# Group-norm attention, 7x7 depthwise convolution, layer norm and GELU MLP

A Trainium2 kernel in raw Bass, and a series of changes to it. Each change is traced through the code, then its result is given.

The kernel normalises two images by groups, projects them to q, k and v, runs T = 16 attention heads in NT = 8 steps each, and then does the output projection, residual, depthwise convolution, layer norm and MLP. For each head the tensor engine computes `scores`, whose row maxima come from the vector engine AHEAD = 13 steps early. The maxima are turned and stored as extra rows of `qs`, so that `scores_t` yields shifted scores, which the scalar engine exponentiates into PR = 4 slots of `pr` and `times_v` multiplies by the values. Three PSUM banks in `BANKS` rotate over score halves, turned tiles and finishing products, and `free` waits for the reader of the use three places back. All order between engines and DMAs comes from explicit semaphores, many of them made by `S(...)`.

## The inputs

The reference program's inputs, by name, type and shape:

~~~text
x: float32 [2, 128, 32, 32]
L0_conv_Wq: float32 [8, 16, 16]
L0_conv_bq: float32 [8, 16]
L0_conv_Wk: float32 [8, 16, 16]
L0_conv_bk: float32 [8, 16]
L0_conv_Wv: float32 [8, 16, 16]
L0_conv_bv: float32 [8, 16]
L0_conv_Wp: float32 [8, 16, 16]
L0_conv_bp: float32 [8, 16]
L1_conv_conv_w: float32 [128, 1, 7, 7]
L1_conv_conv_b: float32 [128]
L1_conv_ln_g: float32 [128]
L1_conv_ln_b: float32 [128]
L1_conv_w1: float32 [128, 512]
L1_conv_b1: float32 [512]
L1_conv_w2: float32 [512, 128]
L1_conv_b2: float32 [128]
~~~

## The kernel

This version passes the check below. Parts that the changes do not touch are left out, as marked.

~~~python
from contextlib import ExitStack
import concourse.bass as bass
from concourse import mybir
F32 = mybir.dt.float32
BF16 = mybir.dt.bfloat16
F32R = mybir.dt.float32r
ACT = mybir.ActivationFunctionType
ALU = mybir.AluOpType
AX = mybir.AxisListType
P = 128
B = 2
HEADS, D = 8, 16
SIDE = 32
N = SIDE * SIDE
T = B * HEADS
NT = N // P
HALF = N // 2
PARTS = 2
TERMS = 3
STACK = TERMS * D
ROWS = STACK + PARTS
GROUP_ROWS = 64
CELLS = 3
Q_ORDER = (0, 0, 1)
K_ORDER = (0, 1, 0)
SCALE = float(D) ** -0.5
VW = 32
PR = 4
KS = 7
PAD = KS // 2
WIDE = SIDE + 2 * PAD
PADDED = WIDE * WIDE
SHIFTS = 4
CG = P // SHIFTS
GROUPS = P // CG
SPAN = 2
TAPS = GROUPS * KS * SPAN
HID = 4 * P
FC = HID // P
PE_RUNS = (7, 10)
DVE_TAPS = (12, 14)
PE_TAPS = tuple(n // SPAN * KS + n % SPAN * SHIFTS for n in PE_RUNS)
PE_ROWS = tuple(-(-n // SPAN) for n in PE_RUNS)
POOL_TAPS = KS * KS - PE_TAPS[0] - DVE_TAPS[0]
PIECES = ((0, 0, N), (1, 0, HALF), (1, HALF, N))
OUTPUTS = PIECES[:-1] + ((1, HALF, HALF + N // 4), (1, HALF + N // 4, N))
SPLIT = tuple(max(SIDE // 2, SIDE // 2 + n - 1 - PAD) for n in PE_ROWS)
TOP = tuple(n + PAD for n in SPLIT)
GN_EPS = 1e-5
LN_EPS = 1e-6
(C_GROUP, C_WQ, C_WK) = range(0, 3 * P, P)
(V_BQ, V_BK, V_BP, V_CB, V_G, V_B, V_B2, V_B1) = range(3 * P, 3 * P + 8)
C_SOON = V_B1 + FC
(C_WV, C_WP, C_ID, C_CENTRE, C_MEAN, C_ONES, C_MASK) = range(C_SOON, C_SOON + 7 * P, P)
C_TAPS = C_MASK + CG
C_CONV = C_TAPS + TAPS
C_END = C_CONV + KS * KS
SUMS_INSIDE = 2 * (2 * KS - 2)
AHEAD = 2 * NT - 3
LATER = 2
UT_AT = 128
GN_AT = 384
TURN_AT = 4
BANKS = (4, 5, 7)
FINISH = {(HEADS, 6): ("oc", 0), (HEADS + 1, 0): ("oc", 1), (HEADS + 1, 2): ("proj", 0), (HEADS + 1, 6): ("proj", 1),
          (T - 2, 4): ("mean",), (T - 2, 6): ("var",)}
def uses_of_banks():
    uses = []
    for n in range(T * NT):
        t, j = divmod(n, NT)
        uses += [("half", n, c) for c in range(2)]
        if j == TURN_AT:
            uses.append(("turn", t))
        if (t, j) in FINISH:
            uses.append(FINISH[t, j])
    return uses
def rows_of(t):
    return t // 2 % 2 * GROUP_ROWS
def cell_of(t):
    return (t // 4 * 2 + t % 2) % CELLS * N
def last_in_cell(t):
    return max(s for s in range(t) if rows_of(s) == rows_of(t) and cell_of(s) == cell_of(t))
def build(nc, x, wpack, bvrow, ones3, w1, w2, out):
    pad_dram = nc.dram_tensor("pad_dram", (P, PADDED + SHIFTS), F32, kind="Internal").ap()
    uses = uses_of_banks()
    bank_of = {use: BANKS[n % len(BANKS)] for n, use in enumerate(uses)}
    previous = {use: uses[n - len(BANKS)] for n, use in enumerate(uses) if n >= len(BANKS)}
    with ExitStack() as ctx:
        def sb(name, shape, dt=F32):
            return ctx.enter_context(nc.sbuf_tensor(name, shape, dt))
        def sem(name):
            return ctx.enter_context(nc.semaphore(name))
# ... lines 93 to 96 left out
        bout = sb("bout", [P, 1])
        hl = sb("hl", [P, B, 2, PARTS, N], F32R)
        qs = sb("qs", [P, CELLS * N], F32R)
        ks = sb("ks", [P, CELLS * N], F32R)
        minus = sb("minus", [PARTS, N])
        yc2 = sb("yc2", [P, B, N])
# ... lines 103 to 134 left out
        ps = ctx.enter_context(nc.psum_tensor("ps", [P, 8, HALF], F32))
# ... lines 136 to 139 left out
        def bank(*use):
            return ps[:, bank_of[use], :]
        def mt_of(s):
            return (bank("turn", s - 1) if s else mi)[0:PARTS * NT, 0:P]
        def ut_of(t):
            return (bank("turn", t + 1) if t + 1 < T else mi)[:, UT_AT:UT_AT + 2 * P]
        def otp_of(t):
            return (us[:, t % 2, :] if t < T - 2 else ut_of(t)).rearrange("p (k q v) -> p q k v", q=4, v=VW)
# ... lines 148 to 165 left out
        def var_out(k):
            return sm[0][:, 0:quarter(k)] if k == 0 else pv[:, P * k:P * k + quarter(k)]
        def scale_out(k):
            return sm[0] if k == 0 else mi
        def quarter(k):
            return (PIECES[k][2] - PIECES[k][1]) // 4
        def tiles(k):
            return (PIECES[k][2] - PIECES[k][1]) // P
        def var_turned(k):
            return sm[0][:, HALF:HALF + NT] if k == 0 else pv[:, 3 * P + NT * k:3 * P + NT * k + tiles(k)]
# ... lines 176 to 179 left out
        ones = w[:, C_ONES:C_ONES + P]
        def vec(c, n=1):
            return w[:, c:c + n]
        def image(tile):
            return tile.rearrange("p (a c) -> p a c", c=SIDE)
        def window(k, tap):
            _, lo, hi = PIECES[k]
            dy, dx = tap // KS, tap % KS
            return xpad[:, 0:PADDED].rearrange("p (a c) -> p a c", c=WIDE)[
                :, lo // SIDE + dy:hi // SIDE + dy, dx:dx + SIDE]
        def weight(tap):
            return w[:, C_CONV + tap:C_CONV + tap + 1]
        made = {}
        def S(name, b=None):
            full = name if b is None else f"{name}_{b}"
            if full not in made:
                made[full] = sem(full)
            return made[full]
# ... lines 198 to 212 left out
        def gn_out(n, k):
            where = bank(("mean", "var")[k]) if n == B else mi
            return where[:, GN_AT + 2 * n + k:GN_AT + 2 * n + k + 1]
        def gn_half(v, n, c, source, *arrived):
            v.wait_ge(*arrived)
            nc.vector.bn_stats(gn_tiles[n][0][:, 6 * c:6 * c + 6],
                               source[:, c * HALF:(c + 1) * HALF]).then_inc(S("gn_stats"), 1)
        def gn_aggregate(v, n):
            v.wait_ge(S("gn_stats"), 2 * n + 2)
            nc.vector.bn_aggr(gn_tiles[n][1][:, :], gn_tiles[n][0][:, :]).then_inc(S("gn_chan"), 1)
        def gn_spread(v, n):
            _, chan, dev, spread, _, _, mean = gn_tiles[n]
            v.wait_ge(S("gn_mean"), n + 1)
            v.wait_ge(S("gn_chan"), n + 1)
            nc.vector.tensor_copy(mean[:, :], gn_out(n, 0)).then_inc(S("gn_mean2"), 1)
            v.wait_ge(S("gn_mean2"), n + 1)
            nc.vector.tensor_tensor(dev[:, :], chan[:, 0:1], mean[:, :], ALU.subtract).then_inc(S("gn_dev"), 1)
            v.wait_ge(S("gn_dev"), n + 1)
            nc.vector.scalar_tensor_tensor(out=spread[:, :], in0=dev[:, :], scalar=dev[:, 0:1], in1=chan[:, 1:2],
                                           op0=ALU.mult, op1=ALU.add).then_inc(S("gn_spread"), 1)
        def gn_vareps(v, n):
            v.wait_ge(S("gn_var"), n + 1)
            nc.vector.tensor_scalar(gn_tiles[n][4][:, :], gn_out(n, 1), GN_EPS, None, ALU.add)\
                .then_inc(S("gn_ve"), 1)
        def gn_shift(v, n):
            rs, mean = gn_tiles[n][5:7]
            v.wait_ge(S("gn_rstd"), n + 1)
            nc.vector.tensor_scalar(nshift[:, n - B:n - B + 1], mean[:, 0:1], rs[:, 0:1], -1.0, ALU.mult, ALU.mult)\
                .then_inc(S("gn_shift"), 1)
        def gn_apply(v, n, source, dest, done):
            rs, mean = gn_tiles[n][5:7]
            v.wait_ge(S("gn_rstd"), n + 1)
            nc.vector.tensor_scalar(dest, source, mean[:, 0:1], rs[:, 0:1],
                                    ALU.subtract, ALU.mult).then_inc(done, 1)
        def gn_pe_mean(t, n):
            t.wait_ge(S("gn_chan"), n + 1)
            nc.tensor.matmul(gn_out(n, 0), group, gn_tiles[n][1][:, 0:1], start=True, stop=True)\
                .then_inc(S("gn_mean"), 1)
        def gn_pe_var(t, n):
            t.wait_ge(S("gn_spread"), n + 1)
            nc.tensor.matmul(gn_out(n, 1), group, gn_tiles[n][3][:, :], start=True, stop=True)\
                .then_inc(S("gn_var"), 1)
        def gn_pool(g, n):
            ve, rs = gn_tiles[n][4:6]
            g.wait_ge(S("gn_ve"), n + 1)
            nc.gpsimd.tensor_tensor(rs[:, :], ve[:, :], power[:, 0:1], ALU.pow).then_inc(S("gn_rstd"), 1)
        def stack(queue, i, t, n, blocks=range(TERMS)):
            order, dst = ((Q_ORDER, qs), (K_ORDER, ks))[i]
            queue.wait_ge(S(f"part{i}{n}", t // HEADS), 2 - t // HEADS)
            h = t % HEADS
            for g in blocks:
                if order[g] == n:
                    queue.dma_start(
                        dst[rows_of(t) + g * D:rows_of(t) + (g + 1) * D, cell_of(t):cell_of(t) + N].bitcast(F32),
                        hl[h * D:(h + 1) * D, t // HEADS, i, n, :].bitcast(F32)).then_inc(S("stack", t), 16)
        inner = xpad[:, 0:PADDED].rearrange("p (a c) -> p a c", c=WIDE)[:, PAD:PAD + SIDE, PAD:PAD + SIDE]
        def x1_rows(b, lo, hi):
            return (image(x1[:, 0, :]) if b == 0 else inner)[:, lo // SIDE:hi // SIDE, :]
        def ends(b, h):
            return ((0, TOP[b] * WIDE), (TOP[b] * WIDE, (SIDE + PE_ROWS[b] - 1) * WIDE))[h]
        def fill_directly(queue, h, shifts):
            lo, hi = ends(1, h)
            queue.wait_ge(S("xpad", 1), h + 1)
            for half in range(2):
                queue.wait_ge(S(f"conv{half}", 0), 1)
            for s in shifts:
                for g in range(GROUPS):
                    queue.dma_start(xr[s * CG:(s + 1) * CG, g, lo:hi], xpad[g * CG:(g + 1) * CG, lo + s:hi + s])\
                        .then_inc(S(f"rep{h}", 1), 16)
        @block.sync
        def _(sp):
            for c in range(2):
                cols = slice(c * HALF, (c + 1) * HALF)
                sp.dma_start(xs[:, 0, cols], x[0][:, cols]).then_inc(S(f"x_half{c}"), 16)
            sp.dma_start(w[:, 0:C_SOON], wpack[:, 0:C_SOON]).then_inc(S("w_soon"), 16)
            sp.dma_start(xs[:, 1, :], x[1]).then_inc(S("x_1"), 16)
            sp.dma_start(w[:, C_SOON:C_END], wpack[:, C_SOON:C_END]).then_inc(S("w"), 16)
            sp.dma_start(bv[:, :], bvrow.rearrange("a p -> p a")).then_inc(S("bv"), 16)
            for n in range(PARTS):
                stack(sp, 0, 0, n)
            stack(sp, 1, 0, 0, (2,))
            stack(sp, 1, 0, 1)
            for i in range(2):
                for n in range(PARTS):
                    stack(sp, i, 1, n)
            sp.dma_start(w1s[:, :], w1).then_inc(S("w12"), 16)
            sp.dma_start(w2s[:, :, :], w2.rearrange("(f p) c -> p f c", p=P)).then_inc(S("w12"), 16)
            sp.wait_ge(S("minus"), 1)
            for r in range(2):
                sp.dma_start(
                    ks[r * GROUP_ROWS + STACK:r * GROUP_ROWS + ROWS, :].bitcast(F32).rearrange("p (a n) -> p a n", n=N),
                    minus[:, :].rearrange("p (a n) -> p a n", a=1).broadcast_to([PARTS, CELLS, N]))\
                    .then_inc(S("kones"), 16)
            for t in range(2, 4):
                for n in range(PARTS):
                    stack(sp, 0, t, n)
                    stack(sp, 1, t, n)
            def row_max(s):
                sp.wait_ge(mt_done, s + 1)
                sp.dma_start(qs[rows_of(s) + STACK:rows_of(s) + ROWS, cell_of(s):cell_of(s) + N].bitcast(F32)
                             .rearrange("r (i p) -> r i p", p=P),
                             mrows[:, s % 2, :].bitcast(F32)).then_inc(s_mrow[s % 2], 16)
            def next_stack(t):
                if t not in (2, 3, 4, 6):
                    sp.wait_ge(st_ready, 2 * NT * (last_in_cell(t) + 1))
                for n in range(PARTS):
                    stack(sp, 0, t, n)
                    stack(sp, 1, t, n)
            def send_pad(b, h):
                lo, hi = ends(b, h)
                sp.wait_ge(S("xpad", b), h + 1)
                sp.dma_start(pad_dram[:, lo + h * (SHIFTS - 1):hi + SHIFTS - 1],
                             xpad[:, lo + h * (SHIFTS - 1):hi + SHIFTS - 1]).then_inc(S(f"pad_sent{h}", b), 16)
            def fill(b, h):
                lo, hi = ends(b, h)
                sp.wait_ge(S(f"pad_sent{h}", b), 16)
                for s in range(SHIFTS):
                    sp.dma_start(xr[s * CG:(s + 1) * CG, :, lo:hi],
                                 pad_dram[:, lo + s:hi + s].rearrange("(g c) n -> c g n", c=CG))\
                        .then_inc(S(f"rep{h}", b), 16)
            row_max(0)
            for t in range(1, T):
                row_max(t)
                if t + 3 < T:
                    next_stack(t + 3)
                if t == T - 5:
                    send_pad(0, 0)
                    send_pad(0, 1)
                elif t == T - 4:
                    fill(0, 0)
                elif t == T - 3:
                    fill(0, 1)
            fill_directly(sp, 0, range(SHIFTS))
            fill_directly(sp, 1, range(SHIFTS // 2))
            for k, (b, lo, hi) in enumerate(OUTPUTS):
                sp.wait_ge(S("fin"), k + 1)
                sp.dma_start(out[b][:, lo:hi], fin[b][:, lo:hi]).then_inc(S("out"), 16)
            sp.wait_ge(S("out"), 16 * len(OUTPUTS))
        @block.gpsimd
        def _(g):
# ... lines 353 to 357 left out
            nc.gpsimd.memset(va[:, :].rearrange("p (t v) -> p t v", v=VW)[:, :, D:D + 1], 1.0).then_inc(S("va0"), 1)
            nc.gpsimd.memset(minus[:, :], -1.0).then_inc(S("minus"), 1)
            g.wait_ge(S("power"), 2)
            gn_pool(g, 0)
            gn_pool(g, 1)
            g.wait_ge(S("w"), 16)
            def split_max(s):
# ... lines 365 to 367 left out
                g.wait_ge(max_done, NT * s + NT)
                high, low = (mparts[:, r, n * NT:(n + 1) * NT] for n in range(PARTS))
                nc.gpsimd.tensor_copy(high, mx[:, r, :]).then_inc(m_step, 1)
                g.wait_ge(m_step, 2 * s + 1)
                nc.gpsimd.tensor_tensor(low, mx[:, r, :], high, ALU.subtract).then_inc(m_step, 1)
            def low_part(i):
                g.wait_ge(S(f"part{i}0", 1), 1)
                g.wait_ge(S(f"copied{i}"), 1)
                nc.gpsimd.tensor_tensor(hl[:, 1, i, 1, :], hl[:, 1, i, 1, :].bitcast(F32), hl[:, 1, i, 0, :].bitcast(F32),
                                        ALU.subtract).then_inc(S(f"part{i}1", 1), 1)
# ... lines 378 to 380 left out
            split_max(1)
            nc.gpsimd.memset(xpad[:, :], 0.0).then_inc(S("xpad0"), 1)
            nc.gpsimd.tensor_tensor(
                wt[:, :, :], w[:, C_TAPS:C_CONV].rearrange("p (m a) -> p m a", a=1).broadcast_to([P, TAPS, CG]),
                w[:, C_MASK:C_MASK + CG].rearrange("p (a c) -> p a c", a=1).broadcast_to([P, TAPS, CG]),
                ALU.mult).then_inc(S("wt"), 1)
            g.wait_ge(S("w12"), 32)
            nc.gpsimd.tensor_scalar(w1g[:, :], w1s[:, :], vec(V_G), 0.0, ALU.mult, ALU.add).then_inc(S("w1g"), 1)
            def added(out, a, b):
                n = steps[0]
                if n:
                    g.wait_ge(S("inside"), n)
                else:
                    g.wait_ge(S("w"), 16)
                if b is None:
                    nc.gpsimd.tensor_scalar(out, a, 1.0, 0.0, ALU.mult, ALU.add).then_inc(S("inside"), 1)
                else:
                    nc.gpsimd.tensor_tensor(out, a, b, ALU.add).then_inc(S("inside"), 1)
                steps[0] += 1
            def sums_inside(line, tap, spread, middle):
# ... lines 401 to 412 left out
            def rows_inside():
                sums_inside(lambda a: rowsums[:, a, :], lambda d: w[:, C_CONV + d * KS:C_CONV + (d + 1) * KS],
                            rowsums[:, PAD + 1:SIDE - PAD, :],
                            rowsums[:, PAD:PAD + 1, :].broadcast_to([P, SIDE - 2 * PAD - 1, KS]))
            def taps_inside():
                sums_inside(lambda c: image(inside)[:, :, c], lambda d: rowsums[:, :, d],
                            image(inside)[:, :, PAD + 1:SIDE - PAD],
                            image(inside)[:, :, PAD:PAD + 1].broadcast_to([P, SIDE, SIDE - 2 * PAD - 1]))
            def pad_image():
                g.wait_ge(S("xpad0"), 1)
                g.wait_ge(S("projected"), 2)
                nc.gpsimd.tensor_tensor(inner, image(xs[:, 0, :]), image(oc[:, 0, :]), ALU.add).then_inc(S("xpad", 0), 2)
                g.wait_ge(S("xpad", 0), 2)
                nc.gpsimd.tensor_copy(image(x1[:, 0, :]), inner).then_inc(S("x1", 0), 1)
            def conv_taps(lo, hi):
                for k in range(lo, hi):
# ... lines 429 to 433 left out
                    else:
# ... lines 435 to 437 left out
                        g.wait_ge(S("pool_product"), k)
                        nc.gpsimd.tensor_tensor(acc_pool, acc_pool, product, ALU.add).then_inc(S("pool_tap"), 1)
            def ln_pow(k):
                g.wait_ge(S("ln_ve"), k + 1)
                nc.gpsimd.tensor_tensor(rstd[:, k, 0:tiles(k)], vareps[:, k, 0:tiles(k)], power[:, 0:tiles(k)],
                                        ALU.pow).then_inc(S("ln_rstd"), 1)
# ... lines 444 to 449 left out
            pad_image()
            g.wait_ge(S("stack", HEADS - 1), 16 * 2 * TERMS)
            conv_taps(0, 2)
            split_max(T - 4)
# ... lines 454 to 466 left out
        def _(a):
# ... lines 468 to 480 left out
            def copy_max(s):
                a.wait_ge(mt_ready, s + 1)
                if s >= 2:
                    a.wait_ge(s_mrow[s % 2], 16 * (s // 2))
                nc.scalar.activation(mrows[:, s % 2, :], mt_of(s), ACT.Copy).then_inc(mt_done, 1)
# ... lines 486 to 493 left out
            for i in range(2):
                a.wait_ge(S(f"proj{i}", 1), 2)
                nc.scalar.activation(hl[:, 1, i, 0, :], projected[1][i], ACT.Identity, bias=vec(V_BQ + i))\
                    .then_inc(S(f"part{i}0", 1), 1)
                nc.scalar.activation(hl[:, 1, i, 1, :].bitcast(F32), projected[1][i], ACT.Identity, bias=vec(V_BQ + i))\
                    .then_inc(S(f"copied{i}"), 1)
            copy_max(0)
            values(1)
            def copy_u(t):
                a.wait_ge(pv_done, NT * t + NT)
                if t >= 2:
                    a.wait_ge(ot_ready, t - 1)
                nc.scalar.activation(u[:, t % 2, :], out_v, ACT.Copy).then_inc(u_ready, 1)
            def head(t, also={}):
                for j in range(NT):
                    n = NT * t + j
                    for c in range(2):
                        a.wait_ge(st_ready, 2 * n + c + 1)
                        if c == 0 and n >= PR:
                            a.wait_ge(pv_done, n - PR + 1)
                        nc.scalar.activation(pr[:, n % PR, c * HALF:(c + 1) * HALF], bank("half", n, c), ACT.Exp,
                                             scale=SCALE).then_inc(exp_done, 1)
                    if j == 0 and t:
                        copy_u(t - 1)
                    if j == TURN_AT and t + 1 < T:
                        copy_max(t + 1)
                        if t:
                            copy_turned(t - 1)
                    if j in also:
                        also[j]()
            def copy_turned(t):
                if t >= 2:
                    a.wait_ge(ot_done, t - 1)
                nc.scalar.activation(us[:, t % 2, :], ut_of(t), ACT.Copy).then_inc(us_ready, 1)
            def copy_oc(c):
                a.wait_ge(S("ot_T", 0), c + 1)
                nc.scalar.activation(oc[:, 0, c * HALF:(c + 1) * HALF], bank("oc", c), ACT.Copy).then_inc(S("oc", 0), 1)
            def copy_proj(c):
                a.wait_ge(S("bout"), 1)
                a.wait_ge(S("projp", 0), c + 1)
                nc.scalar.activation(oc[:, 0, c * HALF:(c + 1) * HALF], bank("proj", c), ACT.Identity, bias=bout[:, 0:1])\
                    .then_inc(S("projected"), 1)
# ... lines 536 to 543 left out
            def ln_square(k):
                b, lo, hi = PIECES[k]
                a.wait_ge(S("centred"), k + 1)
                nc.scalar.activation(sq[b][:, lo:hi], centred[:, lo:hi], ACT.Square).then_inc(S("sq"), 1)
            def ln_centred(k):
                b, lo, hi = PIECES[k]
                nc.scalar.activation(yc[b][:, lo:hi], centred[:, lo:hi], ACT.Copy).then_inc(S("yc"), 1)
            also = {HEADS: {6: lambda: copy_oc(0)}, HEADS + 1: {0: lambda: copy_oc(1), 2: lambda: copy_proj(0), 6: lambda: copy_proj(1)},
                    T - 2: {6: lambda: border(0)}, T - 1: {4: lambda: ln_square(0)}}
            for t in range(T):
                head(t, also.get(t, {}))
            def gelus(k, first=0, end=FC):
                b, lo, hi = PIECES[k]
                for f in range(first, end):
                    a.wait_ge(S("hid"), FC * k + f + 1)
                    a.wait_ge(S("b1"), 1)
                    nc.scalar.activation(hid[b][:, f, lo:hi], sm[f % 2][:, lo:hi], ACT.Gelu,
                                         bias=b1s[:, f:f + 1]).then_inc(S("gelu"), 1)
            copy_u(T - 1)
            ln_centred(0)
            a.wait_ge(S("ot_T", 1), 1)
            nc.scalar.activation(oc[:, 1, 0:HALF], lower[:, 0:HALF], ACT.Copy).then_inc(S("oc", 1), 1)
            gelus(0)
            a.wait_ge(S("rep0", 1), 16 * SHIFTS * GROUPS)
# ... lines 568 to 577 left out
        def _(v):
            def low_part(i, c):
                v.wait_ge(S(f"part{i}0", 0), c + 1)
                cols = slice(c * HALF, (c + 1) * HALF)
                nc.vector.scalar_tensor_tensor(out=hl[:, 0, i, 1, cols], in0=sm[i][:, cols], scalar=vec(V_BQ + i),
                                               in1=hl[:, 0, i, 0, cols].bitcast(F32), op0=ALU.add, op1=ALU.subtract)\
                    .then_inc(S(f"part{i}1", 0), 1)
# ... lines 585 to 598 left out
            gn_vareps(v, 1)
            low_part(1, 1)
            gn_apply(v, 1, xs[:, 1, :], xn[:, 1, :], S("xn", 1))
            v.wait_ge(S("value_bias"), 1)
            nc.vector.tensor_tensor(bout[:, :], mi[:, GN_AT + 4 * B:GN_AT + 4 * B + 1], vec(V_BP), ALU.add)\
                .then_inc(S("bout"), 1)
            def maxima(s, i):
                v.wait_ge(s_ready, NT * s + (i + 1))
                if i == 0 and s >= 2:
                    v.wait_ge(m_step, 2 * s - 2)
                nc.vector.tensor_reduce(mx[:, s % 2, i:i + 1], sm[(NT * s + i) % 2], AX.X, ALU.max).then_inc(max_done, 1)
            def normalise(t):
                r = t % 2
                if t < T - 2:
                    v.wait_ge(us_ready, t + 1)
                else:
                    v.wait_ge(ot_ready, t + 1)
                nc.vector.reciprocal(rden[:, r, :, :], otp_of(t)[:, :, :, D]).then_inc(rd_ready, 1)
                v.wait_ge(rd_ready, t + 1)
                nc.vector.tensor_tensor(
                    ot[:, :, t * D:(t + 1) * D].rearrange("p (q k) d -> p q k d", k=2),
                    otp_of(t)[:, :, :, 0:D],
                    rden[:, r, :, :].rearrange("p q (k a) -> p q k a", a=1).broadcast_to([P, 4, 2, D]), ALU.mult).then_inc(ot_done, 1)
            def head(t, also={}):
                for j in range(NT):
                    maxima(*divmod(NT * t + j + AHEAD, NT))
                    if j == TURN_AT and t:
                        normalise(t - 1)
                    if j in also:
                        also[j]()
            def conv_taps(k, lo, hi=None):
# ... lines 630 to 632 left out
                for n in range(lo, DVE_TAPS[b] if hi is None else min(hi, DVE_TAPS[b])):
                    tap = PE_TAPS[b] + n
                    if n == 0:
                        v.wait_ge(S("xpad", b), 2)
                        if b == 0:
                            v.wait_ge(S("stack", T - 1), 16 * 2 * TERMS)
                        nc.vector.tensor_scalar(sums, window(k, tap), weight(tap), 0.0, ALU.mult, ALU.add)\
                            .then_inc(S("dve_tap", b), 1)
                    else:
                        v.wait_ge(S("dve_tap", b), before + n)
                        nc.vector.scalar_tensor_tensor(out=sums, in0=window(k, tap), scalar=weight(tap), in1=sums,
                                                       op0=ALU.mult, op1=ALU.add).then_inc(S("dve_tap", b), 1)
            def conv_sum(k):
                b, lo, hi = PIECES[k]
                rs = gn_tiles[B + b][5][:, 0:1]
                v.wait_ge(S("dve_tap", b), DVE_TAPS[b] * (k - b + 1))
                if b == 0:
                    v.wait_ge(S("pool_tap"), POOL_TAPS)
                    nc.vector.tensor_tensor(acc[0], acc[0], acc_pool, ALU.add).then_inc(S("acc"), 1)
                    v.wait_ge(S("acc"), 1)
                v.wait_ge(S("border"), b + 1)
                nc.vector.scalar_tensor_tensor(out=acc[b][:, lo:hi], in0=acc[b][:, lo:hi], scalar=rs, in1=diag[:, lo:hi],
                                               op0=ALU.mult, op1=ALU.add).then_inc(S("scaled"), 1)
                v.wait_ge(S("scaled"), k + 1)
                v.wait_ge(S(f"conv{lo // HALF}", b), 1)
                v.wait_ge(S(f"conv{hi // HALF - 1}", b), 1)
                nc.vector.scalar_tensor_tensor(out=y[b][:, lo:hi], in0=conv_out[:, lo:hi], scalar=rs, in1=acc[b][:, lo:hi],
                                               op0=ALU.mult, op1=ALU.add).then_inc(S("y"), 1)
            def ln_copy(k):
                v.wait_ge(S("ln_var"), k + 1)
                nc.vector.tensor_copy(variance[:, k, 0:quarter(k)], var_out(k)).then_inc(S("ln_row"), 1)
            def ln_eps(k):
                v.wait_ge(S("ln_turned"), k + 1)
                nc.vector.tensor_scalar(vareps[:, k, 0:tiles(k)], var_turned(k), LN_EPS, None, ALU.add)\
                    .then_inc(S("ln_ve"), 1)
# ... lines 668 to 682 left out
            def output(k):
                for b, lo, hi in OUTPUTS[k:] if k == len(PIECES) - 1 else OUTPUTS[k:k + 1]:
                    v.wait_ge(S("mlp"), k + 1)
                    nc.vector.scalar_tensor_tensor(out=image(fin[b][:, lo:hi]), in0=image(mlp_out[:, lo:hi]),
                                                   scalar=vec(V_B2), in1=x1_rows(b, lo, hi),
                                                   op0=ALU.add, op1=ALU.add).then_inc(S("fin"), 1)
            def residual_padded(c):
                lo, hi = (0, SPLIT[1] * SIDE) if c == 0 else (SPLIT[1] * SIDE, N)
                if c == 0:
# ... lines 692 to 695 left out
                    v.wait_ge(S("projp", 1), 2)
                nc.vector.scalar_tensor_tensor(out=inner[:, lo // SIDE:hi // SIDE, :], in0=image(lower[:, lo:hi]),
                                               scalar=bout[:, 0:1], in1=image(xs[:, 1, lo:hi]),
                                               op0=ALU.add, op1=ALU.add).then_inc(S("xpad", 1), 1)
            for k in range(AHEAD):
                maxima(*divmod(k, NT))
                if k == 6:
                    v.wait_ge(S("lnb"), 1)
                    nc.vector.tensor_tensor(b1s[:, :], lnb, vec(V_B1, FC), ALU.add).then_inc(S("b1"), 1)
            for t in range(T - 2):
                head(t)
            for k in range(NT * (T - 2) + AHEAD, NT * T):
                maxima(*divmod(k, NT))
            for c in range(2):
                gn_half(v, B, c, x1[:, 0, :], S("x1", 0), 1)
# ... lines 711 to 728 left out
            v.wait_ge(S("ot_T", 1), 2)
            nc.vector.tensor_copy(oc[:, 1, HALF:N], lower[:, HALF:N]).then_inc(S("oc_low"), 1)
            for c in range(2):
                residual_padded(c)
# ... lines 733 to 764 left out
        def _(t_):
            def project(b, i, lo=0, hi=2):
                t_.wait_ge(S("xn", b), 1)
                if b:
                    t_.wait_ge(*((S("va", 0), 1) if i else (S("bout"), 1)))
                for c in range(lo, hi):
                    last = nc.tensor.matmul(projected[b][i][:, c * HALF:(c + 1) * HALF], vec(C_WQ + i * P, P),
                                            xn[:, b, c * HALF:(c + 1) * HALF], start=True, stop=True)
                    last.then_inc(S(f"proj{i}", b), 1)
            def project_v(b, lo, hi):
                t_.wait_ge(S("w"), 16)
                if b:
                    t_.wait_ge(S("copied1"), 1)
                for j in range(lo, hi):
                    o = st[j // 4][:, (j % 4) * P:(j % 4 + 1) * P]
                    last = nc.tensor.matmul(o, xn[:, b, j * P:(j + 1) * P], vec(C_WV, P), start=True, stop=True)
                if hi == NT:
                    last.then_inc(S("projv", b), 1)
            def value_bias():
                t_.wait_ge(S("bv"), 16)
                t_.wait_ge(S("w"), 16)
                t_.wait_ge(S("gn_ve"), B)
                nc.tensor.matmul(mi[:, GN_AT + 4 * B:GN_AT + 4 * B + 1], vec(C_WP, P), bv[:, :], start=True, stop=True)\
                    .then_inc(S("value_bias"), 1)
            def first_bias():
                t_.wait_ge(S("w12"), 32)
                for f in range(FC):
                    last = nc.tensor.matmul(lnb[:, f:f + 1], w1s[:, f * P:(f + 1) * P], vec(V_B), start=True, stop=True)
                last.then_inc(S("lnb"), 1)
            def keep_busy(n, where=pv):
                for _ in range(n):
                    nc.tensor.matmul(where, warm[:, 0:P], warm[:, :], start=True, stop=True)
            t_.wait_ge(S("warm"), 1)
            keep_busy(11)
            t_.wait_ge(S("w_soon"), 16)
            gn_pe_mean(t_, 0)
            keep_busy(2)
            gn_pe_var(t_, 0)
            keep_busy(5)
            project(0, 0)
            gn_pe_mean(t_, 1)
            project(0, 1)
            gn_pe_var(t_, 1)
            project_v(0, 0, NT)
            value_bias()
            project(1, 0)
            def scores(k, c):
                s, i = divmod(k, NT)
                if c == 0:
                    if k >= 2:
                        t_.wait_ge(max_done, k - 1)
                    if i == 0:
                        t_.wait_ge(S("stack", s), 16 * 2 * TERMS)
                rows = slice(rows_of(s), rows_of(s) + STACK)
                last = nc.tensor.matmul(sm[k % 2][:, c * HALF:(c + 1) * HALF],
                                        qs[rows, cell_of(s) + i * P:cell_of(s) + (i + 1) * P],
                                        ks[rows, cell_of(s) + c * HALF:cell_of(s) + (c + 1) * HALF],
                                        start=True, stop=True)
                if c == 1:
                    last.then_inc(s_ready, 1)
            def free(*use):
                if use not in previous:
                    return
                kind, *of = previous[use]
                if kind == "half":
                    n, c = of
                    t_.wait_ge(exp_done, 2 * n + c + 1)
                elif kind == "turn":
                    t_.wait_ge(mt_done, min(of[0] + 2, T))
                    if T - 1 > of[0] > 0:
                        t_.wait_ge(us_ready, of[0])
                    elif of[0]:
                        t_.wait_ge(ot_done, of[0])
                elif kind == "oc":
                    t_.wait_ge(S("oc", 0), of[0] + 1)
                elif kind == "proj":
                    t_.wait_ge(S("projected"), of[0] + 1)
                elif kind == "mean":
                    t_.wait_ge(S("gn_mean2"), B + 1)
                elif kind == "var":
                    t_.wait_ge(S("gn_ve"), B + 1)
            def turn_max(s):
                t_.wait_ge(m_step, 2 * s + 2)
                nc.tensor.transpose(mt_of(s), mparts[:, s % 2, :].bitcast(F32), ident).then_inc(mt_ready, 1)
            def turn_u(t):
                t_.wait_ge(u_ready, t + 1)
                for i in range(2):
                    last = nc.tensor.transpose(ut_of(t)[:, i * P:(i + 1) * P], u[:, t % 2, i * P:(i + 1) * P], ident)
                last.then_inc(ot_ready, 1)
            def scores_t(n, c):
                t, j = divmod(n, NT)
                free("half", n, c)
                if j == 0 and c == 0:
                    t_.wait_ge(s_mrow[t % 2], 16 * (t // 2 + 1))
                rows = slice(rows_of(t), rows_of(t) + ROWS)
                nc.tensor.matmul(bank("half", n, c), ks[rows, cell_of(t) + j * P:cell_of(t) + (j + 1) * P],
                                 qs[rows, cell_of(t) + c * HALF:cell_of(t) + (c + 1) * HALF],
                                 start=True, stop=True).then_inc(st_ready, 1)
            def times_v(n):
                t, j = divmod(n, NT)
                if j == 0 and t:
                    t_.wait_ge(u_ready, t)
                t_.wait_ge(exp_done, 2 * n + 2)
                for q in range(4):
                    last = nc.tensor.matmul(out_v[q * VW:(q + 1) * VW, :], va[:, n * VW:(n + 1) * VW],
                                            pr[:, n % PR, 2 * P * q:2 * P * (q + 1)],
                                            start=(j == 0), stop=(j == NT - 1))
                last.then_inc(pv_done, 1)
            def both_scores(n):
                for c in range(2):
                    scores_t(n, c)
                    if n + AHEAD < NT * T:
                        scores(n + AHEAD, c)
            def head(t, also=()):
                for j in range(NT):
                    n = NT * t + j
                    both_scores(n)
                    if j == TURN_AT:
                        free("turn", t)
                        if t:
                            turn_u(t - 1)
                        if t + 1 < T:
                            turn_max(t + 1)
                    if n < 2:
                        keep_busy(3)
                    if (t, j) in FINISH:
                        finish(*FINISH[t, j])
                    if j % 2 == 0 and n:
                        times_v(n - 2)
                        times_v(n - 1)
                    for at, function, *arguments in also:
                        if at == j:
                            function(*arguments)
            def finish(kind, *of):
                free(kind, *of)
                if kind == "oc":
                    t_.wait_ge(ot_done, HEADS)
                    for i in range(NT // 2):
                        last = nc.tensor.transpose(bank("oc", *of)[:, i * P:(i + 1) * P], ot[:, of[0] * NT // 2 + i, 0:P], ident)
                    last.then_inc(S("ot_T", 0), 1)
                elif kind == "proj":
                    t_.wait_ge(S("oc", 0), of[0] + 1)
                    nc.tensor.matmul(bank("proj", *of), vec(C_WP, P), oc[:, 0, of[0] * HALF:(of[0] + 1) * HALF],
                                     start=True, stop=True).then_inc(S("projp", 0), 1)
                elif kind == "mean":
                    gn_pe_mean(t_, B)
                elif kind == "var":
                    gn_pe_var(t_, B)
            for i in range(2):
                t_.wait_ge(S(f"part{i}1", 0), 2)
            keep_busy(4, sm[0][:, 0:HALF])
            for k in range(AHEAD):
                for c in range(2):
                    scores(k, c)
                if k in (1, 3):
                    project(1, 1, k // 2, k // 2 + 1)
                if k == 4:
                    t_.wait_ge(S("copied0"), 1)
                if k == 5:
                    first_bias()
                if k in (7, 9):
                    project_v(1, 2 * (k - 7), 2 * (k - 5))
                if k == 9:
                    t_.wait_ge(S("b1"), 1)
                    turn_max(0)
                if k in (4, 6, 8, 10, 11, 12):
                    keep_busy(1 + k // 10)
            t_.wait_ge(S("kones"), 32)
            t_.wait_ge(S("va", 1), 1)
            for t in range(T - 2):
                head(t)
            def conv(b, half, lo, hi):
                if lo == 0:
                    t_.wait_ge(S(f"rep{half}", b), 16 * SHIFTS * (GROUPS if b else 1))
# ... lines 939 to 941 left out
                for m in range(lo, hi):
                    dy, e = m // SPAN, m % SPAN
                    at = (dy + half * SIDE // 2) * WIDE + e * SHIFTS
                    for g in range(GROUPS):
                        rows = xr[:, g, at:at + SIDE // 2 * WIDE].rearrange("p (a c) -> p a c", c=WIDE)
                        last = nc.tensor.matmul(conv_out[g * CG:(g + 1) * CG, half * HALF:(half + 1) * HALF],
                                                wt[:, g * KS * SPAN + m, :], rows[:, :, 0:SIDE],
                                                start=(m == 0), stop=(m == PE_RUNS[b] - 1))
                if hi == PE_RUNS[b]:
                    last.then_inc(S(f"conv{half}", b), 1)
            def banks(k):
                _, lo, hi = PIECES[k]
                return [slice(c, c + HALF) for c in range(lo, hi, HALF)]
            def centre_out(k):
                b = PIECES[k][0]
                t_.wait_ge(S("y"), k + 1)
                t_.wait_ge(S("b1"), 1)
                for cols in banks(k):
                    last = nc.tensor.matmul(centred[:, cols], centre, y[b][:, cols], start=True, stop=True)
# ... lines 961 to 986 left out
            def mlp(k, f, c=None):
# ... lines 988 to 991 left out
                elif f >= 2:
                    t_.wait_ge(S("gelu"), FC * k + f - 1)
                for n, cols in enumerate(banks(k)):
                    if c is None or c == n:
                        last = nc.tensor.matmul(sm[f % 2][:, cols], w1g[:, f * P:(f + 1) * P],
                                                yn[:, b, cols], start=True, stop=True)
                if c != 0:
                    last.then_inc(S("hid"), 1)
            def mlp_down(k, f):
                b = PIECES[k][0]
                t_.wait_ge(S("gelu"), FC * k + f + 1)
                if f == 0:
                    if k:
                        t_.wait_ge(S("fin"), 1)
                    else:
                        t_.wait_ge(S("xpad", 1), 2)
                for cols in banks(k):
                    last = nc.tensor.matmul(mlp_out[:, cols], w2s[:, f, :], hid[b][:, f, cols],
                                            start=(f == 0), stop=(f == FC - 1), skip_group_check=True)
                if f == FC - 1:
                    last.then_inc(S("mlp"), 1)
            units = PE_RUNS[0]
            quads = [(conv, 0, n // units, n % units, n % units + 1) for n in range(2 * units)]
            head(T - 2, [(3 + n * 5 // (2 * units), *quads[n]) for n in range(2 * units)])
            head(T - 1, [(3, centre_out, 0), (5, ln_var, 0), (6, ln_turn, 0)])
            times_v(NT * T - 2)
            times_v(NT * T - 1)
            turn_u(T - 1)
            ln_scale(0)
# ... lines 1021 to 1067 left out
def kernel(**inputs):
# ... lines 1069 to 1071 left out
    def get(name):
        return np.ascontiguousarray(inputs[name])
    def heads_on_diagonal(m):
        full = np.zeros((P, P), m.dtype)
        for h in range(HEADS):
            full[h * D:(h + 1) * D, h * D:(h + 1) * D] = m[h].T
        return full
# ... lines 1079 to 1082 left out
    mask = np.tile(np.eye(CG, dtype=f32), (SHIFTS, 1))
# ... lines 1084 to 1105 left out
    args = [nc.dram_tensor(n, a.shape, mybir.dt.from_np(a.dtype), kind="ExternalInput").ap()
            for n, a in arrays.items()]
    out = nc.dram_tensor("out", (B, P, N), F32, kind="ExternalOutput").ap()
# ... lines 1109 to 1112 left out
~~~

## The check

Each version is built for the chip and then run in the instruction-level simulator with its race detector on. The run must end, and the outputs must be finite and agree with the reference within bounds. A version can fail by a data race (a PSUM bank conflict among them), a semaphore race, a deadlock, NaN or inf, wrong values, a read of memory that it has not written, or a refusal by the build. The simulator fills memory that was never written with NaN and refuses most reads of bytes that still belong to an earlier tile.

## Change 1, to the kernel above

~~~diff
--- before.py
+++ after.py
@@ -288,6 +288,7 @@
             sp.dma_start(xs[:, 1, :], x[1]).then_inc(S("x_1"), 16)
             sp.dma_start(w[:, C_SOON:C_END], wpack[:, C_SOON:C_END]).then_inc(S("w"), 16)
             sp.dma_start(bv[:, :], bvrow.rearrange("a p -> p a")).then_inc(S("bv"), 16)
+            sp.dma_start(w1s[:, :], w1).then_inc(S("w1"), 16)
             for n in range(PARTS):
                 stack(sp, 0, 0, n)
             stack(sp, 1, 0, 0, (2,))
@@ -295,8 +296,7 @@
             for i in range(2):
                 for n in range(PARTS):
                     stack(sp, i, 1, n)
-            sp.dma_start(w1s[:, :], w1).then_inc(S("w12"), 16)
-            sp.dma_start(w2s[:, :, :], w2.rearrange("(f p) c -> p f c", p=P)).then_inc(S("w12"), 16)
+            sp.dma_start(w2s[:, :, :], w2.rearrange("(f p) c -> p f c", p=P)).then_inc(S("w2"), 16)
             sp.wait_ge(S("minus"), 1)
             for r in range(2):
                 sp.dma_start(
@@ -384,7 +384,7 @@
                 wt[:, :, :], w[:, C_TAPS:C_CONV].rearrange("p (m a) -> p m a", a=1).broadcast_to([P, TAPS, CG]),
                 w[:, C_MASK:C_MASK + CG].rearrange("p (a c) -> p a c", a=1).broadcast_to([P, TAPS, CG]),
                 ALU.mult).then_inc(S("wt"), 1)
-            g.wait_ge(S("w12"), 32)
+            g.wait_ge(S("w1"), 16)
             nc.gpsimd.tensor_scalar(w1g[:, :], w1s[:, :], vec(V_G), 0.0, ALU.mult, ALU.add).then_inc(S("w1g"), 1)
             def added(out, a, b):
                 n = steps[0]
@@ -602,6 +602,8 @@
             v.wait_ge(S("value_bias"), 1)
             nc.vector.tensor_tensor(bout[:, :], mi[:, GN_AT + 4 * B:GN_AT + 4 * B + 1], vec(V_BP), ALU.add)\
                 .then_inc(S("bout"), 1)
+            v.wait_ge(S("lnb"), 1)
+            nc.vector.tensor_tensor(b1s[:, :], lnb, vec(V_B1, FC), ALU.add).then_inc(S("b1"), 1)
             def maxima(s, i):
                 v.wait_ge(s_ready, NT * s + (i + 1))
                 if i == 0 and s >= 2:
@@ -699,9 +701,6 @@
                                                op0=ALU.add, op1=ALU.add).then_inc(S("xpad", 1), 1)
             for k in range(AHEAD):
                 maxima(*divmod(k, NT))
-                if k == 6:
-                    v.wait_ge(S("lnb"), 1)
-                    nc.vector.tensor_tensor(b1s[:, :], lnb, vec(V_B1, FC), ALU.add).then_inc(S("b1"), 1)
             for t in range(T - 2):
                 head(t)
             for k in range(NT * (T - 2) + AHEAD, NT * T):
@@ -787,7 +786,8 @@
                 nc.tensor.matmul(mi[:, GN_AT + 4 * B:GN_AT + 4 * B + 1], vec(C_WP, P), bv[:, :], start=True, stop=True)\
                     .then_inc(S("value_bias"), 1)
             def first_bias():
-                t_.wait_ge(S("w12"), 32)
+                t_.wait_ge(S("w1"), 16)
+                t_.wait_ge(S("gn_ve"), B)
                 for f in range(FC):
                     last = nc.tensor.matmul(lnb[:, f:f + 1], w1s[:, f * P:(f + 1) * P], vec(V_B), start=True, stop=True)
                 last.then_inc(S("lnb"), 1)
@@ -806,7 +806,9 @@
             project(0, 1)
             gn_pe_var(t_, 1)
             project_v(0, 0, NT)
+            first_bias()
             value_bias()
+            t_.wait_ge(S("b1"), 1)
             project(1, 0)
             def scores(k, c):
                 s, i = divmod(k, NT)
@@ -885,13 +887,12 @@
                             turn_u(t - 1)
                         if t + 1 < T:
                             turn_max(t + 1)
-                    if n < 2:
-                        keep_busy(3)
+                    if n < LATER:
+                        keep_busy(2)
                     if (t, j) in FINISH:
                         finish(*FINISH[t, j])
-                    if j % 2 == 0 and n:
-                        times_v(n - 2)
-                        times_v(n - 1)
+                    if n >= LATER:
+                        times_v(n - LATER)
                     for at, function, *arguments in also:
                         if at == j:
                             function(*arguments)
@@ -912,7 +913,7 @@
                     gn_pe_var(t_, B)
             for i in range(2):
                 t_.wait_ge(S(f"part{i}1", 0), 2)
-            keep_busy(4, sm[0][:, 0:HALF])
+            keep_busy(3, sm[0][:, 0:HALF])
             for k in range(AHEAD):
                 for c in range(2):
                     scores(k, c)
@@ -925,10 +926,9 @@
                 if k in (7, 9):
                     project_v(1, 2 * (k - 7), 2 * (k - 5))
                 if k == 9:
-                    t_.wait_ge(S("b1"), 1)
                     turn_max(0)
-                if k in (4, 6, 8, 10, 11, 12):
-                    keep_busy(1 + k // 10)
+                if k >= 4 and k not in (7, 9):
+                    keep_busy(2)
             t_.wait_ge(S("kones"), 32)
             t_.wait_ge(S("va", 1), 1)
             for t in range(T - 2):
@@ -1001,6 +1001,7 @@
                 b = PIECES[k][0]
                 t_.wait_ge(S("gelu"), FC * k + f + 1)
                 if f == 0:
+                    t_.wait_ge(S("w2"), 16)
                     if k:
                         t_.wait_ge(S("fin"), 1)
                     else:
~~~

The change loads w1s earlier under its own semaphore, adds a first_bias call and the b1s sum before project(1, 0), and issues times_v once per step, LATER steps behind. Two things are to be checked: whether both first_bias calls write lnb only when no other engine still needs those PSUM bytes, and whether pv_done can reach the count copy_u awaits at j == 0 without further exponentials.

`first_bias` now waits `t_.wait_ge(S("gn_ve"), B)`. The count 2 comes from `gn_vareps` for n = 0 and 1, each of which follows `gn_spread` through `gn_var`, so the four vector reads of `gn_out` in `mi` are over. The early call precedes `value_bias`. The Trainium skill (PSUM — Partial Sum Buffer) says matmuls complete in program order, and the vector engine reads `mi` for `bout`, then `lnb`, only after `value_bias`. Both writes have therefore landed. The call at k == 5 follows the wait on `b1` and the wait on `copied0`, so the read of `lnb` and the scalar reads of `projected[1][0]` have ended.

`copy_u(t - 1)` awaits `pv_done` = 8t with the exponentials of n = 8t issued. `times_v(8t - 1)` is issued at n = 8t + 1 and needs `exp_done` 16t. The `both_scores(8t + 1)` before it reuses halves (8t - 1, 1) and (8t, 0), freed at 16t and 16t + 1. At (HEADS + 1, 0) the inserted use raises this to 16t + 2, also issued. The count is reached.

Verdict: it passes the check.

Result: the version passed the check.

## Change 2, on top of change 1

~~~diff
--- before.py
+++ after.py
@@ -513,7 +513,7 @@
                             a.wait_ge(pv_done, n - PR + 1)
                         nc.scalar.activation(pr[:, n % PR, c * HALF:(c + 1) * HALF], bank("half", n, c), ACT.Exp,
                                              scale=SCALE).then_inc(exp_done, 1)
-                    if j == 0 and t:
+                    if j == LATER - 1 and t:
                         copy_u(t - 1)
                     if j == TURN_AT and t + 1 < T:
                         copy_max(t + 1)
@@ -919,10 +919,10 @@
                     scores(k, c)
                 if k in (1, 3):
                     project(1, 1, k // 2, k // 2 + 1)
+                if k == 2:
+                    keep_busy(1, st[1])
                 if k == 4:
                     t_.wait_ge(S("copied0"), 1)
-                if k == 5:
-                    first_bias()
                 if k in (7, 9):
                     project_v(1, 2 * (k - 7), 2 * (k - 5))
                 if k == 9:
~~~

The change moves copy_u to step LATER - 1 of each head, drops the first_bias call at k == 5, and adds a keep_busy matmul into st[1] at k == 2. Two things are to be checked: whether st[1] holds nothing still to be read when keep_busy overwrites it, and whether copy_u reads out_v after the previous head's last times_v and before the next head's first.

`project_v(0, 0, NT)` fills `st[1]` with j = 4 to 7, and `project(1, 1, 0, 1)` at k == 1 waits for `va_0` before the tensor engine goes on, the same wait that the k == 3 write into `st` makes. The wait on `copied1` in `project_v(1, ...)` shows that `projected[1][1]` shares `st`. Its k == 1 matmul writes columns 0:HALF and its k == 3 matmul writes HALF:N, the half matching `st[1]`, with `start=True`. The scalar engine reads it only at `proj1_1` = 2, after k == 3. What `keep_busy` writes at k == 2 is replaced before any read.

In head t the scalar engine issues the exponentials of n = 8t and 8t + 1, then `copy_u(t - 1)` waits for `pv_done` 8t. `times_v(8t - 1)` is issued at n = 8t + 1 and needs only `exp_done` 16t. `times_v(8t)`, at n = 8t + 2, has j == 0 and waits for `u_ready` t, which `copy_u(t - 1)` raises. The read lies between the two.

The early `first_bias` remains, so `lnb` and `b1` still reach 1.

Verdict: it passes the check.

Result: the version passed the check.

## Change 3, on top of change 2

~~~diff
--- before.py
+++ after.py
@@ -513,7 +513,7 @@
                             a.wait_ge(pv_done, n - PR + 1)
                         nc.scalar.activation(pr[:, n % PR, c * HALF:(c + 1) * HALF], bank("half", n, c), ACT.Exp,
                                              scale=SCALE).then_inc(exp_done, 1)
-                    if j == LATER - 1 and t:
+                    if j == 0 and t:
                         copy_u(t - 1)
                     if j == TURN_AT and t + 1 < T:
                         copy_max(t + 1)
~~~

The change moves copy_u(t - 1) on the scalar engine from step LATER - 1 back to step 0 of head t. Two things are to be checked: whether the tensor engine can reach times_v(NT * t - 1) while the scalar engine waits on pv_done in copy_u, and whether the banks reused by both_scores at steps 0 and 1 are released by exponentials issued before that wait.

In head t the scalar engine issues both halves of n = 8t, which bring `exp_done` to 16t + 2, and then waits for `pv_done` 8t. On the tensor engine, `if n >= LATER:` places `times_v(8t - 2)` at step 0 and `times_v(8t - 1)` at step 1. They need `exp_done` 16t - 2 and 16t, and with j = 6 and 7 they do not wait for `u_ready`. `scores_t` at j == 0 waits for the row maxima that `copy_max(t)` supplied at step 4 of head t - 1. The count 8t is reached, and `times_v(8t)` then waits for `u_ready` t.

`previous` looks three uses back. Step 0 needs halves (8t - 2, 1) and (8t - 1, 0), at `exp_done` 16t - 2 and 16t - 1. Step 1 needs (8t - 1, 1) and (8t, 0), at 16t and 16t + 1. The `("oc", 1)` use at (HEADS + 1, 0) moves step 1 to (8t, 0) and (8t, 1), at 16t + 2. A `FINISH` use at step 6 of head t - 1 is released by the scalar copy at that step or, for `("var",)`, by `gn_vareps` on the vector engine. None of these needs `copy_u(t - 1)`.

Verdict: it passes the check.

Result: the version passed the check.

## Change 4, to the kernel above

~~~diff
--- before.py
+++ after.py
@@ -806,7 +806,9 @@
             project(0, 1)
             gn_pe_var(t_, 1)
             project_v(0, 0, NT)
+            first_bias()
             value_bias()
+            t_.wait_ge(S("b1"), 1)
             project(1, 0)
             def scores(k, c):
                 s, i = divmod(k, NT)
~~~

The change adds a first_bias call before value_bias and a tensor-engine wait on b1 before project(1, 0), keeping the later first_bias call. Two things are to be checked: whether the vector read of lnb into b1s is ordered against both first_bias writes, and whether b1 can be incremented without any tensor-engine instruction that comes after the new wait.

`lnb` is raised to 1 by the early call and to 2 by the call at k == 5. The vector engine reads it after `maxima` for k = 6, which waits for `s_ready` 7. `scores(6, 1)`, which supplies the seventh count, follows the k == 5 call on the tensor engine, whose matmuls complete in program order. The read is placed after both writes. The early call can also finish: its `w12` = 32 needs the stacks of heads 0 and 1, which come from `project(0, 0)` and `project(0, 1)` ahead of it.

The only instruction that raises `b1` is the sum under `if k == 6:` in the vector engine's AHEAD loop. In front of it `maxima(0, 0)` waits for `s_ready` 1, and seven such counts are needed before the sum. `s_ready` is raised only by `scores(k, 1)`, and `scores(0, 1)` comes after `project(1, 0)`, behind the new wait.

The tensor engine stands at `b1` = 0 wanting 1, and the vector engine at `s_ready` = 0 wanting 1. With no maxima, `turn_max(0)`, `copy_max(0)` and `row_max(0)` never come either. The kernel deadlocks.

Verdict: it deadlocks.

Result: the version deadlocked.

~~~text
DeadlockException: Deadlock detected!
simulate(): machine quiescent with 31 timeline(s) still parked — deadlock:
  core 0 I-103: parked on SemWait { wait: SyncWait { sync_type: semaphore, id: 104, ant_name: Some("mt_done"), wait_mode: sem_ge_imm, wait_value: Some(1), wait_reg: None }, receive_overhead_ns: 0 }
  core 0 I-1448: parked on SemWait { wait: SyncWait { sync_type: semaphore, id: 100, ant_name: Some("s_ready"), wait_mode: sem_ge_imm, wait_value: Some(1), wait_reg: None }, receive_overhead_ns: 7 }
  core 0 I-1450: parked on DeviceAcquire { device: Engine { engine: DVE, component: WAIT_STAGE }, role: OTHER, parts: DeviceParts { mask: 65535, mode: 0 } }
  core 0 I-1452: parked on DeviceAcquire { device: Engine { engine: DVE, component: WAIT_STAGE }, role: OTHER, parts: DeviceParts { mask: 65535, mode: 0 } }
[cut]
~~~

## Change 5, on top of change 2

~~~diff
--- before.py
+++ after.py
@@ -296,7 +296,8 @@
             for i in range(2):
                 for n in range(PARTS):
                     stack(sp, i, 1, n)
-            sp.dma_start(w2s[:, :, :], w2.rearrange("(f p) c -> p f c", p=P)).then_inc(S("w2"), 16)
+            sp.dma_start(w1s[:, :], w1).then_inc(S("w12"), 16)
+            sp.dma_start(w2s[:, :, :], w2.rearrange("(f p) c -> p f c", p=P)).then_inc(S("w12"), 16)
             sp.wait_ge(S("minus"), 1)
             for r in range(2):
                 sp.dma_start(
@@ -513,7 +514,7 @@
                             a.wait_ge(pv_done, n - PR + 1)
                         nc.scalar.activation(pr[:, n % PR, c * HALF:(c + 1) * HALF], bank("half", n, c), ACT.Exp,
                                              scale=SCALE).then_inc(exp_done, 1)
-                    if j == LATER - 1 and t:
+                    if j == 0 and t:
                         copy_u(t - 1)
                     if j == TURN_AT and t + 1 < T:
                         copy_max(t + 1)
@@ -786,8 +787,7 @@
                 nc.tensor.matmul(mi[:, GN_AT + 4 * B:GN_AT + 4 * B + 1], vec(C_WP, P), bv[:, :], start=True, stop=True)\
                     .then_inc(S("value_bias"), 1)
             def first_bias():
-                t_.wait_ge(S("w1"), 16)
-                t_.wait_ge(S("gn_ve"), B)
+                t_.wait_ge(S("w12"), 32)
                 for f in range(FC):
                     last = nc.tensor.matmul(lnb[:, f:f + 1], w1s[:, f * P:(f + 1) * P], vec(V_B), start=True, stop=True)
                 last.then_inc(S("lnb"), 1)
~~~

The change loads w1s a second time, counts that load and the w2s load on w12, makes first_bias wait on w12 alone, and moves copy_u to step 0. Two things are to be checked: whether the w1g scaling's read of w1s is ordered against both loads, and whether the semaphore w2 that mlp_down awaits is still incremented.

`w1s` is now the destination of two DMAs on the sync queue, the first raising `w1` and the second `w12`. Between them sync waits only on `part...` semaphores inside `stack`, which count products of the projections. `w1` is awaited solely by gpsimd, before the `w1g` scaling, since `first_bias` now waits for `w12`. The Trainium skill (DMA: Bandwidth & Descriptors) says two DMAs through one queue are pipelined, and a later one may finish writing before an earlier one; only the completion semaphore orders them. The second write of `w1s` is therefore unordered against the first, which is a data race. The `w1g` read waits on `w1` alone, but it stands after `split_max(1)`, whose maxima need scores issued behind `first_bias` and its `w12` 32, so it follows the second load. Both loads carry the same `w1`, so on a chip the overlapping writes would not change the bytes.

The `w2s` load now raises `w12`, and nothing raises `w2`. `mlp_down` with f == 0 still waits for `w2` 16, so the tensor engine would stop there for good. That wait lies after all the heads, while the two loads are issued in sync's opening lines, so the race is met first.

Verdict: it fails with a data race.

Result: the version failed with a data race.

~~~text
RaceCondition: Single-core race (core 0)
WRITE(w1s) without proper synchronization with prior op WRITE(w1s) that updates w1 to 16, but this WRITE only waited on w1 >= 0. Both are SDMA packets (numbered per (queue, engine) ring, over the whole run, in the order their producers registered them): prior is packets on HWDGE queue of SP (qSPDynamicHW) engines 0,1,2,3,4,5,6,7,8,9,10,11,12,13,14,15 (#6 on engine 0); current is packets on HWDGE queue of SP (qSPDynamicHW) engines 0,1,2,3,4,5,6,7,8,9,10,11,12,13,14,15 (#18 on engine 0): same ring (engine 0), but no packet from #6 up to (not including) #18 carries DMB or WB, and a bit on the lat [cut]
[cut]
~~~

## Change 6, on top of change 2

~~~diff
--- before.py
+++ after.py
@@ -513,7 +513,7 @@
                             a.wait_ge(pv_done, n - PR + 1)
                         nc.scalar.activation(pr[:, n % PR, c * HALF:(c + 1) * HALF], bank("half", n, c), ACT.Exp,
                                              scale=SCALE).then_inc(exp_done, 1)
-                    if j == LATER - 1 and t:
+                    if j == 0 and t:
                         copy_u(t - 1)
                     if j == TURN_AT and t + 1 < T:
                         copy_max(t + 1)
@@ -806,9 +806,7 @@
             project(0, 1)
             gn_pe_var(t_, 1)
             project_v(0, 0, NT)
-            first_bias()
             value_bias()
-            t_.wait_ge(S("b1"), 1)
             project(1, 0)
             def scores(k, c):
                 s, i = divmod(k, NT)
@@ -887,12 +885,13 @@
                             turn_u(t - 1)
                         if t + 1 < T:
                             turn_max(t + 1)
-                    if n < LATER:
-                        keep_busy(2)
+                    if n < 2:
+                        keep_busy(3)
                     if (t, j) in FINISH:
                         finish(*FINISH[t, j])
-                    if n >= LATER:
-                        times_v(n - LATER)
+                    if j % 2 == 0 and n:
+                        times_v(n - 2)
+                        times_v(n - 1)
                     for at, function, *arguments in also:
                         if at == j:
                             function(*arguments)
~~~

The change removes the early first_bias call and the tensor-engine wait on b1, issues times_v in pairs at even steps, and moves copy_u to step 0. Two things are to be checked: whether copy_u's wait on pv_done at step 0 is met by the paired times_v calls, and whether the vector engine's wait on lnb before maxima still has a producer.

With `if j % 2 == 0 and n:`, step 0 of head t issues `times_v(8t - 2)` and `times_v(8t - 1)` after `both_scores(8t)`. They need `exp_done` 16t - 2 and 16t, all from head t - 1. `copy_u(t - 1)` at step 0 waits for `pv_done` 8t with the exponentials of n = 8t already issued, so that count would be reached.

The vector engine runs `v.wait_ge(S("lnb"), 1)` after the `bout` sum and before its first `maxima`. `lnb` is raised only at the end of `first_bias`. The version it starts from calls that function once, before `value_bias`, and the diff removes that call. The function is still defined but never called, so `lnb` stays at 0 and the vector engine stops there.

The tensor engine goes on through `project(1, 0)` and the scores of k = 0 and 1. At k = 2, `scores(2, 0)` waits for `max_done` 1, and no maximum has been computed. `turn_max(0)` is never issued, `copy_max(0)` has nothing to copy, and `row_max(0)` waits for `mt_done` 1. The kernel deadlocks before the first head.

Verdict: it deadlocks.

Result: the version deadlocked.

~~~text
DeadlockException: Deadlock detected!
simulate(): machine quiescent with 41 timeline(s) still parked — deadlock:
  core 0 I-103: parked on SemWait { wait: SyncWait { sync_type: semaphore, id: 104, ant_name: Some("mt_done"), wait_mode: sem_ge_imm, wait_value: Some(1), wait_reg: None }, receive_overhead_ns: 0 }
  core 0 I-1448: parked on SemWait { wait: SyncWait { sync_type: semaphore, id: 212, ant_name: Some("lnb"), wait_mode: sem_ge_imm, wait_value: Some(1), wait_reg: None }, receive_overhead_ns: 7 }
  core 0 I-1450: parked on DeviceAcquire { device: Engine { engine: DVE, component: WAIT_STAGE }, role: OTHER, parts: DeviceParts { mask: 65535, mode: 0 } }
  core 0 I-1452: parked on DeviceAcquire { device: Engine { engine: DVE, component: WAIT_STAGE }, role: OTHER, parts: DeviceParts { mask: 65535, mode: 0 } }
[cut]
~~~

## Change 7, on top of change 2

~~~diff
--- before.py
+++ after.py
@@ -19,7 +19,7 @@
 TERMS = 3
 STACK = TERMS * D
 ROWS = STACK + PARTS
-GROUP_ROWS = 64
+MAXIMA, VALUES = 64, 0
 CELLS = 3
 Q_ORDER = (0, 0, 1)
 K_ORDER = (0, 1, 0)
@@ -74,12 +74,8 @@
         if (t, j) in FINISH:
             uses.append(FINISH[t, j])
     return uses
-def rows_of(t):
-    return t // 2 % 2 * GROUP_ROWS
 def cell_of(t):
-    return (t // 4 * 2 + t % 2) % CELLS * N
-def last_in_cell(t):
-    return max(s for s in range(t) if rows_of(s) == rows_of(t) and cell_of(s) == cell_of(t))
+    return t % CELLS * N
 def build(nc, x, wpack, bvrow, ones3, w1, w2, out):
     pad_dram = nc.dram_tensor("pad_dram", (P, PADDED + SHIFTS), F32, kind="Internal").ap()
     uses = uses_of_banks()
@@ -263,8 +259,18 @@
             for g in blocks:
                 if order[g] == n:
                     queue.dma_start(
-                        dst[rows_of(t) + g * D:rows_of(t) + (g + 1) * D, cell_of(t):cell_of(t) + N].bitcast(F32),
+                        dst[MAXIMA + g * D:MAXIMA + (g + 1) * D, cell_of(t):cell_of(t) + N].bitcast(F32),
                         hl[h * D:(h + 1) * D, t // HEADS, i, n, :].bitcast(F32)).then_inc(S("stack", t), 16)
+        def whole_stack(queue, t):
+            for n in range(PARTS):
+                for i in range(2):
+                    stack(queue, i, t, n)
+        def second_stack(queue, t):
+            queue.wait_ge(S("stack", t), 16 * 2 * TERMS)
+            cols = slice(cell_of(t), cell_of(t) + N)
+            for side in (qs, ks):
+                queue.dma_start(side[VALUES:VALUES + STACK, cols].bitcast(F32),
+                                side[MAXIMA:MAXIMA + STACK, cols].bitcast(F32)).then_inc(S("second", t), 16)
         inner = xpad[:, 0:PADDED].rearrange("p (a c) -> p a c", c=WIDE)[:, PAD:PAD + SIDE, PAD:PAD + SIDE]
         def x1_rows(b, lo, hi):
             return (image(x1[:, 0, :]) if b == 0 else inner)[:, lo // SIDE:hi // SIDE, :]
@@ -293,31 +299,27 @@
                 stack(sp, 0, 0, n)
             stack(sp, 1, 0, 0, (2,))
             stack(sp, 1, 0, 1)
-            for i in range(2):
-                for n in range(PARTS):
-                    stack(sp, i, 1, n)
+            whole_stack(sp, 1)
+            second_stack(sp, 0)
             sp.dma_start(w2s[:, :, :], w2.rearrange("(f p) c -> p f c", p=P)).then_inc(S("w2"), 16)
             sp.wait_ge(S("minus"), 1)
-            for r in range(2):
-                sp.dma_start(
-                    ks[r * GROUP_ROWS + STACK:r * GROUP_ROWS + ROWS, :].bitcast(F32).rearrange("p (a n) -> p a n", n=N),
-                    minus[:, :].rearrange("p (a n) -> p a n", a=1).broadcast_to([PARTS, CELLS, N]))\
-                    .then_inc(S("kones"), 16)
-            for t in range(2, 4):
-                for n in range(PARTS):
-                    stack(sp, 0, t, n)
-                    stack(sp, 1, t, n)
+            sp.dma_start(
+                ks[VALUES + STACK:VALUES + ROWS, :].bitcast(F32).rearrange("p (a n) -> p a n", n=N),
+                minus[:, :].rearrange("p (a n) -> p a n", a=1).broadcast_to([PARTS, CELLS, N])).then_inc(S("kones"), 16)
+            whole_stack(sp, 2)
+            second_stack(sp, 1)
             def row_max(s):
                 sp.wait_ge(mt_done, s + 1)
-                sp.dma_start(qs[rows_of(s) + STACK:rows_of(s) + ROWS, cell_of(s):cell_of(s) + N].bitcast(F32)
+                sp.dma_start(qs[VALUES + STACK:VALUES + ROWS, cell_of(s):cell_of(s) + N].bitcast(F32)
                              .rearrange("r (i p) -> r i p", p=P),
                              mrows[:, s % 2, :].bitcast(F32)).then_inc(s_mrow[s % 2], 16)
-            def next_stack(t):
-                if t not in (2, 3, 4, 6):
-                    sp.wait_ge(st_ready, 2 * NT * (last_in_cell(t) + 1))
-                for n in range(PARTS):
-                    stack(sp, 0, t, n)
-                    stack(sp, 1, t, n)
+            def next_stacks(t):
+                if t + 2 < T:
+                    sp.wait_ge(s_ready, NT * t)
+                    whole_stack(sp, t + 2)
+                if t >= 2:
+                    sp.wait_ge(st_ready, 2 * NT * (t - 1))
+                second_stack(sp, t + 1)
             def send_pad(b, h):
                 lo, hi = ends(b, h)
                 sp.wait_ge(S("xpad", b), h + 1)
@@ -333,8 +335,8 @@
             row_max(0)
             for t in range(1, T):
                 row_max(t)
-                if t + 3 < T:
-                    next_stack(t + 3)
+                if t + 1 < T:
+                    next_stacks(t)
                 if t == T - 5:
                     send_pad(0, 0)
                     send_pad(0, 1)
@@ -817,7 +819,7 @@
                         t_.wait_ge(max_done, k - 1)
                     if i == 0:
                         t_.wait_ge(S("stack", s), 16 * 2 * TERMS)
-                rows = slice(rows_of(s), rows_of(s) + STACK)
+                rows = slice(MAXIMA, MAXIMA + STACK)
                 last = nc.tensor.matmul(sm[k % 2][:, c * HALF:(c + 1) * HALF],
                                         qs[rows, cell_of(s) + i * P:cell_of(s) + (i + 1) * P],
                                         ks[rows, cell_of(s) + c * HALF:cell_of(s) + (c + 1) * HALF],
@@ -857,8 +859,9 @@
                 t, j = divmod(n, NT)
                 free("half", n, c)
                 if j == 0 and c == 0:
+                    t_.wait_ge(S("second", t), 32)
                     t_.wait_ge(s_mrow[t % 2], 16 * (t // 2 + 1))
-                rows = slice(rows_of(t), rows_of(t) + ROWS)
+                rows = slice(VALUES, VALUES + ROWS)
                 nc.tensor.matmul(bank("half", n, c), ks[rows, cell_of(t) + j * P:cell_of(t) + (j + 1) * P],
                                  qs[rows, cell_of(t) + c * HALF:cell_of(t) + (c + 1) * HALF],
                                  start=True, stop=True).then_inc(st_ready, 1)
@@ -929,7 +932,7 @@
                     turn_max(0)
                 if k >= 4 and k not in (7, 9):
                     keep_busy(2)
-            t_.wait_ge(S("kones"), 32)
+            t_.wait_ge(S("kones"), 16)
             t_.wait_ge(S("va", 1), 1)
             for t in range(T - 2):
                 head(t)
~~~

The change keeps two copies of each head's stack, MAXIMA rows for scores and VALUES rows for scores_t, with second_stack copying one to the other. Two things are to be checked: whether whole_stack(t + 2) overwrites its MAXIMA cell only after that cell's scores and second_stack reads end, and whether second_stack(t + 1) overwrites its VALUES cell only after scores_t of head t - 2.

`cell_of` repeats every three heads, so `whole_stack(sp, t + 2)` replaces head t - 1 in the MAXIMA rows. `next_stacks(t)` first waits for `s_ready` 8t, which the scores of heads 0 to t - 1 supply. `second_stack(t - 1)` reads the same cell with two DMAs of 16 each. `scores_t` of head t - 1 waits for `second` at 32, and `turn_max(t)` follows it at step 4 of that head. `copy_max(t)` then raises `mt_done` to t + 1, which sync awaits in `row_max(t)` just before. Both kinds of read have ended.

In the VALUES rows, `second_stack(sp, t + 1)` replaces head t - 2. `st_ready` gains 16 per head, so the awaited `2 * NT * (t - 1)` covers heads 0 to t - 2. At t = 1 the cell is unused. `row_max(s)` writes rows 48 and 49 after `mt_done` s + 1, long after head s - 3's `scores_t`.

The tensor engine needs stack t + 2 at n = 8t + 3, and sync's waits for it rest on head t - 1. One `kones` DMA gives the awaited 16. No circle forms.

Verdict: it passes the check.

Result: the version passed the check.
